# Respreading the conversion of the expert up-projection weights over the pipeline steps, and moving it within the scalar and vector engines' step bodies

A Trainium2 kernel in raw Bass, reviewed for correctness before it was run.

## The reference

~~~python
import numpy as np
import jax
import jax.numpy as jnp
def _softmax(x, axis=-1):
    return jax.nn.softmax(x, axis=axis)
def _gelu(x):
    return jax.nn.gelu(x, approximate=True)
def _silu(x):
    return jax.nn.silu(x)
def _sigmoid(x):
    return jax.nn.sigmoid(x)
def _layernorm(x, axis=-1, eps=1e-05):
    m = jnp.mean(x, axis=axis, keepdims=True)
    v = jnp.var(x, axis=axis, keepdims=True)
    return (x - m) / jnp.sqrt(v + eps)
def _scatter_add(tgt, idx, src, axis=0):
    return tgt.at[idx].add(src)
def _segment_sum(src, seg, n):
    return jax.ops.segment_sum(src, seg, n)
kernel_name = 'mk_xattn_ffn_d1_seqx_r8_cacaa6'
def setup_inputs(seed: int=0):
    np.random.seed(seed)
    _w = jnp.asarray
    def _rec_inputs():
        import jax
        import jax.numpy as jnp
        _rk = jax.random.key(seed)
        x = -0.0003929 + 0.9999 * jax.random.normal(jax.random.fold_in(_rk, 1), (128, 64, 128), jnp.float32)
        _lenS = 64 - jax.random.randint(jax.random.fold_in(_rk, 7), (128,), 0, max(1, 64 // 4) + 1, jnp.int32)
        _lenS2 = 64 - jax.random.randint(jax.random.fold_in(_rk, 8), (128,), 0, max(1, 64 // 4) + 1, jnp.int32)
        _ctx_1024P = jax.random.normal(jax.random.fold_in(_rk, 11), (128, 16, 128), jnp.float32)
        _ctx_1024c = jax.random.dirichlet(jax.random.fold_in(_rk, 511), 0.3 * jnp.ones((16,), jnp.float32), (128, 64))
        _ctx_1024t = jnp.einsum('bsk,bkd->bsd', _ctx_1024c, _ctx_1024P)
        _ctx_1024t = _ctx_1024t * jax.lax.rsqrt(jnp.mean(jnp.square(_ctx_1024t)) + 1e-12) * 0.953939
        ctx_1024 = 2.81802e-05 + 1.00001 * (_ctx_1024t + 0.3 * jax.random.normal(jax.random.fold_in(_rk, 611), (128, 64, 128), jnp.float32))
        return (x, ctx_1024)
    x, ctx_1024 = _rec_inputs()
    def _L0_xattn_setup():
        import jax, jax.numpy as jnp
        import numpy as np
        B_SZ, T_LEN, C_DIM = (4, 512, 128)
        def _wkv_scan(ek, v, ew):
            def step(carry, xt):
                A, Bd = carry
                ekt, vt = xt
                out = (A, Bd)
                A2 = ew * A + ekt * vt
                B2 = ew * Bd + ekt
                return ((A2, B2), out)
            init = (jnp.zeros_like(ek[:, 0]), jnp.zeros_like(ek[:, 0]))
            xs = (jnp.moveaxis(ek, 1, 0), jnp.moveaxis(v, 1, 0))
            _, (A, Bd) = jax.lax.scan(step, init, xs)
            return (jnp.moveaxis(A, 0, 1), jnp.moveaxis(Bd, 0, 1))
        def _birwkv(r, k, v, w, u):
            wc = w.reshape(-1)
            uc = u.reshape(-1)
            ew = jnp.exp(wc)
            ek = jnp.exp(k)
            Af, Bf = _wkv_scan(ek, v, ew)
            Ab, Bb = _wkv_scan(ek[:, ::-1], v[:, ::-1], ew)
            Ab = Ab[:, ::-1]
            Bb = Bb[:, ::-1]
            cur = jnp.exp(uc + k)
            wkv = (Af + Ab + cur * v) / (Bf + Bb + cur)
            return jax.nn.sigmoid(r) * wkv
        key = jax.random.key(seed)
        k1, k2, k3, k4, k5 = jax.random.split(key, 5)
        r = jax.random.normal(k1, (B_SZ, T_LEN, C_DIM), dtype=jnp.float32)
        k = jax.random.normal(k2, (B_SZ, T_LEN, C_DIM), dtype=jnp.float32)
        v = jax.random.normal(k3, (B_SZ, T_LEN, C_DIM), dtype=jnp.float32)
        w = -(0.3 + jax.random.uniform(k4, (1, 1, C_DIM), dtype=jnp.float32))
        u = jax.random.normal(k5, (1, 1, C_DIM), dtype=jnp.float32) * 0.1
        return {'r': r, 'k': k, 'v': v, 'w': w, 'u': u}
    _L0_xattn_all = _L0_xattn_setup()
    _L0_xattn_in = {k: v for k, v in _L0_xattn_all.items() if k in ('w', 'u')}
    del _L0_xattn_all
    def _L0_ffn_setup():
        import jax, jax.numpy as jnp
        import numpy as np
        D = 128
        E = 12
        HS = 2 * D
        HR = 3 * D
        TAU = 1.5
        def _geglu(h):
            a, g = jnp.split(h, 2, axis=-1)
            return a * jax.nn.gelu(g, approximate=False)
        key = jax.random.key(seed)
        ks = jax.random.split(key, 12)
        def xavier(k, shape):
            fan_in, fan_out = (shape[-2], shape[-1])
            lim = jnp.sqrt(6.0 / (fan_in + fan_out))
            return jax.random.uniform(k, shape, jnp.float32, -lim, lim)
        x = jax.random.normal(ks[0], (2, 128, D), jnp.float32)
        Ws1 = xavier(ks[1], (D, 2 * HS))
        bs1 = jnp.zeros((2 * HS,), jnp.float32)
        Ws2 = xavier(ks[2], (HS, D))
        bs2 = jnp.zeros((D,), jnp.float32)
        We1 = xavier(ks[3], (E, D, 2 * HR))
        be1 = jnp.zeros((E, 2 * HR), jnp.float32)
        We2 = xavier(ks[4], (E, HR, D))
        be2 = jnp.zeros((E, D), jnp.float32)
        Wr = xavier(ks[5], (D, E))
        br = jnp.zeros((E,), jnp.float32)
        return {'x': x, 'Ws1': Ws1, 'bs1': bs1, 'Ws2': Ws2, 'bs2': bs2, 'We1': We1, 'be1': be1, 'We2': We2, 'be2': be2, 'Wr': Wr, 'br': br}
    _L0_ffn_all = _L0_ffn_setup()
    _L0_ffn_in = {k: v for k, v in _L0_ffn_all.items() if k in ('Ws1', 'bs1', 'Ws2', 'bs2', 'We1', 'be1', 'We2', 'be2', 'Wr', 'br')}
    del _L0_ffn_all
    return {'x': x, 'ctx_1024': ctx_1024, 'L0_xattn_w': _L0_xattn_in['w'], 'L0_xattn_u': _L0_xattn_in['u'], 'L0_ffn_Ws1': _L0_ffn_in['Ws1'], 'L0_ffn_bs1': _L0_ffn_in['bs1'], 'L0_ffn_Ws2': _L0_ffn_in['Ws2'], 'L0_ffn_bs2': _L0_ffn_in['bs2'], 'L0_ffn_We1': _L0_ffn_in['We1'], 'L0_ffn_be1': _L0_ffn_in['be1'], 'L0_ffn_We2': _L0_ffn_in['We2'], 'L0_ffn_be2': _L0_ffn_in['be2'], 'L0_ffn_Wr': _L0_ffn_in['Wr'], 'L0_ffn_br': _L0_ffn_in['br']}
def reference(x, ctx_1024, L0_xattn_w, L0_xattn_u, L0_ffn_Ws1, L0_ffn_bs1, L0_ffn_Ws2, L0_ffn_bs2, L0_ffn_We1, L0_ffn_be1, L0_ffn_We2, L0_ffn_be2, L0_ffn_Wr, L0_ffn_br):
    import jax
    import jax.numpy as jnp
    def _L0_xattn_ref(r, k, v, w, u):
        import jax, jax.numpy as jnp
        import numpy as np
        B_SZ, T_LEN, C_DIM = (4, 512, 128)
        def _wkv_scan(ek, v, ew):
            def step(carry, xt):
                A, Bd = carry
                ekt, vt = xt
                out = (A, Bd)
                A2 = ew * A + ekt * vt
                B2 = ew * Bd + ekt
                return ((A2, B2), out)
            init = (jnp.zeros_like(ek[:, 0]), jnp.zeros_like(ek[:, 0]))
            xs = (jnp.moveaxis(ek, 1, 0), jnp.moveaxis(v, 1, 0))
            _, (A, Bd) = jax.lax.scan(step, init, xs)
            return (jnp.moveaxis(A, 0, 1), jnp.moveaxis(Bd, 0, 1))
        def _birwkv(r, k, v, w, u):
            wc = w.reshape(-1)
            uc = u.reshape(-1)
            ew = jnp.exp(wc)
            ek = jnp.exp(k)
            Af, Bf = _wkv_scan(ek, v, ew)
            Ab, Bb = _wkv_scan(ek[:, ::-1], v[:, ::-1], ew)
            Ab = Ab[:, ::-1]
            Bb = Bb[:, ::-1]
            cur = jnp.exp(uc + k)
            wkv = (Af + Ab + cur * v) / (Bf + Bb + cur)
            return jax.nn.sigmoid(r) * wkv
        return _birwkv(r, k, v, w, u)
    def _L0_ffn_ref(x, Ws1, bs1, Ws2, bs2, We1, be1, We2, be2, Wr, br):
        import jax, jax.numpy as jnp
        import numpy as np
        D = 128
        E = 12
        HS = 2 * D
        HR = 3 * D
        TAU = 1.5
        def _geglu(h):
            a, g = jnp.split(h, 2, axis=-1)
            return a * jax.nn.gelu(g, approximate=False)
        B, T, Dm = x.shape
        xf = x.reshape(-1, Dm)
        ys = _geglu(xf @ Ws1 + bs1) @ Ws2 + bs2
        logits = (xf @ Wr + br) / TAU
        top_val, top_idx = jax.lax.top_k(logits, 2)
        top_w = jax.nn.softmax(top_val, axis=-1)
        onehot = jax.nn.one_hot(top_idx, E, dtype=x.dtype)
        w = jnp.einsum('nke,nk->ne', onehot, top_w)
        h = jnp.einsum('nd,edh->enh', xf, We1) + be1[:, None, :]
        act = _geglu(h)
        yE = jnp.einsum('enh,ehd->end', act, We2) + be2[:, None, :]
        yr = jnp.einsum('end,ne->nd', yE, w)
        return (ys + yr).reshape(B, T, Dm)
    x = x + _L0_xattn_ref(_layernorm(x, axis=-1), ctx_1024, ctx_1024, L0_xattn_w, L0_xattn_u)
    x = x + _L0_ffn_ref(_layernorm(x, axis=-1), L0_ffn_Ws1, L0_ffn_bs1, L0_ffn_Ws2, L0_ffn_bs2, L0_ffn_We1, L0_ffn_be1, L0_ffn_We2, L0_ffn_be2, L0_ffn_Wr, L0_ffn_br)
    return x
_drawn_inputs = setup_inputs
def setup_inputs(seed=0):
    import zlib
    import numpy as np
    out = dict(_drawn_inputs(seed))
    spreads = {'L0_ffn_bs1': (0.0, 0.1),
     'L0_ffn_bs2': (0.0, 0.1),
     'L0_ffn_be1': (0.0, 0.1),
     'L0_ffn_be2': (0.0, 0.1),
     'L0_ffn_br': (0.0, 0.1)}
    factors = {'L0_xattn_u': 5.608}
    for name, (base, spread) in spreads.items():
        noise = np.random.default_rng([zlib.crc32(name.encode()), seed]).standard_normal(out[name].shape)
        drawn = base * np.exp(spread * noise) if base else spread * noise
        out[name] = jnp.asarray(drawn.astype(out[name].dtype))
    for name, factor in factors.items():
        out[name] = (out[name] * factor).astype(out[name].dtype)
    return out
~~~

## The kernel before

This version passed the check below.

Parts that the change does not touch are left out, as marked.

~~~python
from contextlib import ExitStack
import concourse.bass as bass
from concourse import mybir
ALU = mybir.AluOpType
ACT = mybir.ActivationFunctionType
AX = mybir.AxisListType
F32 = mybir.dt.float32
F16 = mybir.dt.float16
BF16 = mybir.dt.bfloat16
I32 = mybir.dt.int32
U32 = mybir.dt.uint32
PE = mybir.EngineType.PE
P = 128
EPS = 1e-5
TAU = 1.5
UP = 256.0
DOWN = 1.0 / UP
def xattn_ffn_kernel(nc, x, ctx_in, w, u, Ws1, bs1, Ws2, bs2, We1, be1, We2, be2, Wr, br, out):
    BATCH, T_LEN, C = x.shape
    E = Wr.shape[1]
    N = BATCH * T_LEN
    G = 1024
    J = G // P
    H = G // 2
    JH = H // P
    NG = N // G
    HS = Ws2.shape[0]
    HR = We2.shape[1]
    KS, KR = HS // P, HR // P
    S = 256
    NT = 2 * N // S + E - 1
    CAP = N + S
    ROW = P + 2
    W = 5
    PADROW = E * CAP
    NOWHERE = 1 << 20
    assert C == P and KR == 3 and KS == 2 and NG % 2 == 0 and E == 12 and H % T_LEN == 0
    xg_d = x.rearrange("b t c -> (b t) c").rearrange("(g j p) c -> g p j c", j=J, p=P)
    cg_d = ctx_in.rearrange("b t c -> (b t) c").rearrange("(g j p) c -> g p j c", j=J, p=P)
    og_d = out.rearrange("b t c -> (b t) c").rearrange("(g j p) c -> g p j c", j=J, p=P)
    sorted_d = nc.dram_tensor("sorted_rows", (E * CAP + S, ROW), F32, kind="Internal").ap()
    parts_d = nc.dram_tensor("bias_parts", (3, (E + 1) * C), BF16, kind="Internal").ap()
    y_d = nc.dram_tensor("expert_out", (2 * N, P), F32, kind="Internal").ap()
    yg_d = y_d.rearrange("(g j p k) c -> g p j (k c)", j=J, p=P, k=2)
    with ExitStack() as ctx:
        def sb(name, shape, dt):
            return ctx.enter_context(nc.sbuf_tensor(name, shape, dt))
        def ps(name, shape, dt):
            return ctx.enter_context(nc.psum_tensor(name, shape, dt))
        def sem(name):
            return ctx.enter_context(nc.semaphore(name))
        acc = sb("acc", [P, NG * J, C], F32)
        w1h = sb("w1h", [P, E * 2 * HR], F16)
        w1l = sb("w1l", [P, E * 2 * HR], F16)
# ... lines 55 to 63 left out
        NB = E * 2 * KR + 2 * KS + 2
        WROW, UROW = NB - 2, NB - 1
# ... lines 66 to 76 left out
        epsc = sb("epsc", [P, 1], F32)
        scale1 = sb("scale1", [P, NG * J], F32)
        bias1 = sb("bias1", [P, NG * J], F32)
        eidx = sb("eidx", [P, E], F32)
        ebase = sb("ebase", [P, E], F32)
# ... lines 82 to 130 left out
        b2t = hidw[0:E + 1, 2 * C:4 * C].bitcast(BF16)[:, 0:3 * C].rearrange("p (m c) -> p m c", m=3)
        batches = [(0, 1), (1, NG // 2), (NG // 2, NG)]
        tiles1 = [(b1 - b0) * J for b0, b1 in batches]
        first = [hidw[:, 4 * C + 13 * b0 * J:4 * C + 13 * b1 * J] for b0, b1 in batches]
        bns1 = [f[:, 0:6 * n].rearrange("p (t k) -> p t k", k=6) for f, n in zip(first, tiles1)]
        mv1 = [f[:, 6 * n:8 * n].rearrange("p (t k) -> p t k", k=2) for f, n in zip(first, tiles1)]
        lnl1, lng1, lnv1, lnm1, lnr1 = ([f[:, (8 + k) * n:(9 + k) * n] for f, n in zip(first, tiles1)] for k in range(5))
        assert NT <= P and 4 * C + 13 * NG * J <= 2 * KS * H
        ctw = ct[:, :, :, :].rearrange("p a j c -> p (a j c)")
        tin = ctw[:, 0:W * 2 * ROW].rearrange("p (s h r) -> p s h r", s=W, h=2)
# ... lines 141 to 218 left out
        upg_done = sem("upg_done")
        upa_done = sem("upa_done")
        gl_done = sem("gl_done")
        hid_done = sem("hid_done")
        yp_done = sem("yp_done")
        acc_done = sem("acc_done")
        whi_done = sem("whi_done")
        wlo_done = sem("wlo_done")
        cnt_done = sem("cnt_done")
        tab_step = sem("tab_step")
        tcol_done = sem("tcol_done")
        trow_done = sem("trow_done")
        tab_done = sem("tab_done")
        padded = sem("padded")
        t_in = [sem(f"t_in{k}") for k in range(W)]
        t_out = [sem(f"t_out{k}") for k in range(W)]
        txp_done = sem("txp_done")
        tx_done = sem("tx_done")
        tg_done = sem("tg_done")
        ta_done = sem("ta_done")
        tgl_done = sem("tgl_done")
        thid_done = sem("thid_done")
        typ_done = sem("typ_done")
        ty_done = sem("ty_done")
        y_in = [sem(f"y_in{k}") for k in range(2)]
        add1 = sem("add1")
        sum_done = sem("sum_done")
        out_done = sem("out_done")
        SW_LOADS, POOL_CONSTS, DVE_CONSTS, META, TABS = 16 * 10, 18, 11, 4, 4
        LNS = 7
        def grp(i, c):
            return 2 * i + c
        def turn(i, c):
            return i + c // 2 + 1
        def steps(eng, body):
            for i in range(2):
                body(i, 0)
                body(i, 1)
            with eng.Fori(2, NG // 2) as i:
                body(i, 0)
                body(i, 1)
            body(NG // 2, 0)
            body(NG // 2, 1)
        def stages(i, c):
            if isinstance(i, int):
                s = grp(i, c)
                return s < NG, 1 <= s <= NG, 2 <= s <= NG + 1, 3 <= s
            return True, True, True, True
        def experts(i, c):
            when = {0: (0, 1), 1: (2, 3), 2: (4, 5), 3: (6, 7), NG: (8, 9), NG + 1: (10, 11)}
            return when.get(grp(i, c), ()) if isinstance(i, int) else ()
        def ifat(eng, i, c, back, sm, value):
            if not isinstance(i, int) or grp(i, c) >= back:
                eng.wait_ge(sm, value)
        def alone(eng):
            eng.sem_inc(passed, 1)
        with nc.Block() as block:
            @block.sync
            def _(sp):
                def loads(i, c):
                    if not stages(i, c)[0]:
                        return
                    k, g = c % 2, grp(i, c)
                    ifat(sp, i, c, 2, ctxT_done, 2 * (g - 2) + 2)
                    sp.dma_start(ct[:, k, :, :], cg_d[g, :, :, :]).then_inc(ctx_ld[k], 16)
                def weights(i, c):
                    for e in experts(i, c):
                        if e >= 2:
                            sp.wait_ge(wlo_done, e - 1)
                        sp.dma_start(wst[:, e % 2, :], We1[e, :, :]).then_inc(w_ld[e % 2], 16)
                sp.dma_start(vrow[0:E * 2 * KR, :], be1.rearrange("e (k p) -> (e k) p", p=P)).then_inc(sw_in, 16)
                sp.dma_start(vrow[E * 2 * KR:WROW, :], bs1.rearrange("(k p) -> k p", p=P)).then_inc(sw_in, 16)
                sp.dma_start(vrow[WROW:UROW, :], w[0, :, :]).then_inc(sw_in, 16)
                sp.dma_start(vrow[UROW:NB, :], u[0, :, :]).then_inc(sw_in, 16)
                sp.dma_start(b2f[0:E, :], be2).then_inc(sw_in, 16)
                sp.dma_start(b2f[E:E + 1, :], bs2.rearrange("(a c) -> a c", a=1)).then_inc(sw_in, 16)
                sp.dma_start(brb[:, :], br.partition_broadcast(P)).then_inc(sw_in, 16)
                sp.dma_start(wrf[:, :], Wr).then_inc(sw_in, 16)
                sp.dma_start(s1f[:, :], Ws1).then_inc(sw_in, 16)
                sp.dma_start(s2[:, :, :], Ws2.rearrange("(k p) d -> p k d", p=P)).then_inc(sw_in, 16)
                def body(i, c):
                    loads(i, c)
                    if isinstance(i, int) and grp(i, c) in (0, 1):
                        for b in ((0, 1), (2,))[grp(i, c)]:
                            for g in range(*batches[b]):
                                sp.dma_start(acc[:, g * J:(g + 1) * J, :], xg_d[g, :, :, :]).then_inc(x_in[b], 16)
                    weights(i, c)
                    if isinstance(i, int) and grp(i, c) == 1:
                        sp.wait_ge(dve_const, DVE_CONSTS)
                        sp.dma_start(parts_d.rearrange("m (e c) -> e m c", c=C), b2t[:, :, :]).then_inc(parts_out, 16)
                        sp.wait_ge(pool_const, POOL_CONSTS)
                        sp.dma_start(sorted_d[PADROW:PADROW + S, :].rearrange("(h p) r -> p h r", p=P),
                                     pad[:, :, :]).then_inc(pad_out, 16)
                        sp.wait_ge(parts_out, 16)
                        sp.dma_start(b2s[:, :], parts_d).then_inc(parts_in, 16)
                    if isinstance(i, int) and grp(i, c) == 2:
                        sp.dma_start(w2[:, :, :], We2.rearrange("e (k p) d -> p (e k) d", p=P)).then_inc(w2_in, 16)
                steps(sp, body)
                sp.wait_ge(tab_done, 1)
# ... lines 318 to 326 left out
                for k in range(2):
                    sp.wait_ge(scat[k], 16 * 2 * J * (NG // 2))
            @block.gpsimd
            def _(pool):
# ... lines 331 to 363 left out
                def chain(sm, base, stat, guessed, v, m, r, guess, scale, bias, sign, free):
                    def small(n, out, in0, in1):
                        if not (isinstance(base, int) and base == 0 and n == 0):
                            pool.wait_ge(sm, base + n)
                            alone(pool)
# ... lines 369 to 391 left out
                def secondnorm(i, c):
# ... lines 393 to 398 left out
                    def free():
                        if not isinstance(i, int) or g >= 1:
                            pool.wait_ge(xn_done, g)
                            alone(pool)
# ... lines 403 to 423 left out
                def body(i, c):
                    begin, end, ffn, tail = stages(i, c)
                    if isinstance(i, int) and grp(i, c) == 0:
                        firstnorm(0)
# ... lines 428 to 437 left out
            def _(act):
# ... lines 439 to 451 left out
                def reciprocal(i, c, h):
                    n = 2 * grp(i, c) + h
                    act.wait_ge(den_done, n + 1)
                    if not (isinstance(i, int) and n == 0):
                        act.wait_ge(x2_done, n)
                    nc.scalar.activation(rcp[:, :], dens[:, :], ACT.Ln).then_inc(dln_done, 1)
# ... lines 458 to 465 left out
                def gelu(i, c, h, f):
                    n = 4 * grp(i, c) + 2 * h + f
                    act.wait_ge(upg_done, n + 1)
                    if not (isinstance(i, int) and n <= 1):
                        act.wait_ge(hid_done, n - 1)
                    nc.scalar.activation(gl[:, f, :], (p_g, p_ct)[f][:, :], ACT.Gelu, scale=DOWN,
# ... lines 472 to 482 left out
                def guess(i, c):
                    g = grp(i, c)
                    act.wait_ge(mv_done, g + 1)
                    ifat(act, i, c, 1, ln_step, LNS * g)
                    nc.scalar.activation(lnl[:, :], mv[:, :, 1], ACT.Ln, bias=epsc[:, 0:1]).then_inc(lnl_done, 1)
                    act.wait_ge(lnl_done, g + 1)
                    nc.scalar.activation(lng[:, :], lnl[:, :], ACT.Exp, scale=-0.5).then_inc(guess_done, 1)
                def weights(i, c):
                    for e in experts(i, c):
                        act.wait_ge(w_ld[e % 2], 16 * (e // 2 + 1))
                        nc.scalar.activation(w1h[:, e * 2 * HR:(e + 1) * 2 * HR], wst[:, e % 2, :], ACT.Copy,
                                             scale=UP).then_inc(whi_done, 1)
                def sigmoids(i, c):
                    k, g = c % 2, grp(i, c)
                    for b in range(3):
                        if isinstance(i, int) and g == batches[b][0]:
                            act.wait_ge(first_step, LNS * (b + 1))
                    ifat(act, i, c, 2, den_done, 2 * (g - 2) + 2)
                    alone(act)
                    for j in range(J):
                        ins = nc.scalar.activation(nsig[:, k, j, :], acc[:, g * J + j, :], ACT.Exp,
                                                   scale=scale1[:, bass.ds(g * J + j, 1)],
                                                   bias=bias1[:, bass.ds(g * J + j, 1)])
                    ins.then_inc(nsig_done, 1)
                def normed(i, c):
                    k, g = c % 2, grp(i, c)
                    act.wait_ge(ln_step, LNS * (g + 1))
                    ifat(act, i, c, 1, lo_done, g)
                    alone(act)
                    for j in range(J):
                        ins = nc.scalar.activation(xn[:, j, :], acc[:, g * J + j, :], ACT.Identity,
                                                   scale=lnscale[:, j:j + 1], bias=lnbias[:, j:j + 1])
                    ins.then_inc(xn_done, 1)
                def high(i, c):
                    k, g = c % 2, grp(i, c)
                    act.wait_ge(xn_done, g + 1)
                    ifat(act, i, c, 2, xTp_done, 2 * (g - 2) + 2)
                    ifat(act, i, c, 2, scat[k], 16 * 2 * J * (turn(i, c) - 1))
                    alone(act)
                    nc.scalar.activation(rows[:, k, :, 0, 0:C // 2].bitcast(F16), xn[:, :, :],
                                         ACT.Copy).then_inc(hi_done, 1)
                def body(i, c):
                    begin, end, ffn, tail = stages(i, c)
                    if end:
                        reciprocal(i, c - 1, 1)
                    if begin:
                        exps(i, c, 0)
                    if ffn:
                        outx(i, c - 2, 0)
                        outx(i, c - 2, 1)
                    if begin:
                        exps(i, c, 1)
                    if not begin:
                        weights(i, c)
                    if end:
                        guess(i, c - 1)
                    if isinstance(i, int) and grp(i, c) == 0:
                        firstguess(0)
                    if begin:
                        sigmoids(i, c)
                    if end:
                        normed(i, c - 1)
                    if end:
                        high(i, c - 1)
                    if ffn:
                        weigh(i, c - 2)
                    if begin:
                        reciprocal(i, c, 0)
                    if isinstance(i, int) and grp(i, c) in (0, 1):
                        firstguess(grp(i, c) + 1)
                    if ffn:
                        nc.scalar.preload_act_table_set("gelu_and_others")
                        gelu(i, c - 2, 0, 0)
                        gelu(i, c - 2, 0, 1)
                        gelu(i, c - 2, 1, 0)
                        gelu(i, c - 2, 1, 1)
                        if end:
                            nc.scalar.preload_act_table_set("natural_log_exp_and_others")
                    if begin:
                        weights(i, c)
                steps(act, body)
            @block.vector
            def _(dve):
                n = [0]
                def const(ins, wait=True):
                    n[0] += 1
                    ins.then_inc(dve_const, 1)
                    if wait:
                        dve.wait_ge(dve_const, n[0])
                dve.wait_ge(sw_in, SW_LOADS)
                dve.wait_ge(act_const, 4)
                dve.wait_ge(pool_const, POOL_CONSTS)
                const(nc.vector.tensor_copy(decay[:, :], ewu[:, 0:1].to_broadcast([P, 2 * H + 1])))
                const(nc.vector.memset(decay[:, 0:2 * H + 1:T_LEN], 0.0), False)
                const(nc.vector.tensor_scalar(diagu[:, :], identf[:, :], ewu[:, 1:2], None, ALU.mult), False)
                const(nc.vector.tensor_scalar(vup[:, :], vcol[:, :], UP, None, ALU.mult), False)
                const(nc.vector.scalar_tensor_tensor(s1l[:, :], s1f[:, :], UP, s1h[:, :], ALU.mult, ALU.subtract), False)
                const(nc.vector.scalar_tensor_tensor(wrl[:, :], wrf[:, :], UP, wrh[:, :], ALU.mult, ALU.subtract), False)
                const(nc.vector.tensor_scalar(b2r[:, :], b2f[:, :], UP, None, ALU.mult))
                const(nc.vector.tensor_copy(b2t[:, 0, :], b2r[:, :]))
                const(nc.vector.tensor_tensor(b2f[:, :], b2r[:, :], b2t[:, 0, :], ALU.subtract))
                const(nc.vector.tensor_copy(b2t[:, 1, :], b2f[:, :]))
                const(nc.vector.tensor_tensor(b2t[:, 2, :], b2f[:, :], b2t[:, 1, :], ALU.subtract))
                assert n[0] == DVE_CONSTS
                def ekv(i, c, h):
                    g = grp(i, c)
                    dve.wait_ge(ek_done, 2 * g + h + 1)
                    nc.vector.tensor_tensor(ek[:, c % 2, h, 0, :], ek[:, c % 2, h, 1, :], p_ct[:, :],
                                            ALU.mult).then_inc(ekv_done, 1)
                def scan(i, c, h):
                    g = grp(i, c)
                    dve.wait_ge(ekv_done, 2 * g + h + 1)
                    ifat(dve, i, c, 1, np_done, 2 * (g - 1) + h + 1)
                    src = ek[:, c % 2, h, :, :].rearrange("p v n -> p (v n)")
                    nc.vector.tensor_tensor_scan(fw[:, h, 1:2 * H + 1], decay[:, 0:2 * H], src, 0.0,
                                                 ALU.mult, ALU.add).then_inc(swept, 1)
                    nc.vector.tensor_tensor_scan(back(bw[:, h, 0:2 * H]), back(decay[:, 1:2 * H + 1]), back(src), 0.0,
                                                 ALU.mult, ALU.add).then_inc(swept, 1)
                def cutoff(i, c, h):
                    g = grp(i, c)
                    dve.wait_ge(swept, 4 * g + 2 * h + 2)
                    nc.vector.memset(fw[:, h, T_LEN:2 * H + 1:T_LEN], 0.0)
                    nc.vector.memset(bw[:, h, 0:2 * H:T_LEN], 0.0).then_inc(scan_done, 1)
                def back(a):
                    p, (_, m) = a.ap[0], a.ap[-1]
                    return bass.AP(a.tensor, a.offset + m - 1, [list(p), [-1, m]])
                def den(i, c, h):
                    k, g = c % 2, grp(i, c)
                    dve.wait_ge(dp_done, 2 * g + h + 1)
                    dve.wait_ge(nsig_done, g + 1)
                    if not (isinstance(i, int) and g == 0 and h == 0):
                        dve.wait_ge(x2_done, 2 * g + h)
                    nc.vector.scalar_tensor_tensor(dens[:, :], nsig[:, k, h * JH:(h + 1) * JH, :].rearrange("p j c -> p (j c)"),
# ... lines 616 to 721 left out
                def stats(i, c):
# ... lines 723 to 734 left out
                    ins.then_inc(mv_done, 1)
                def weights(i, c):
                    for e in experts(i, c):
                        dve.wait_ge(whi_done, e + 1)
# ... lines 739 to 745 left out
                def body(i, c):
                    begin, end, ffn, tail = stages(i, c)
                    s = grp(i, c)
                    if end:
                        quotient(i, c - 1, 1)
                    if begin:
                        ekv(i, c, 0)
                    if end:
                        refine(i, c - 1, 1)
                    if tail:
                        addffn(i, c - 3, 0)
                    if end:
                        add(i, c - 1, 1)
                        stats(i, c - 1)
                    if begin:
                        scan(i, c, 0)
                    if ffn:
                        logits(i, c - 2)
                    if begin:
                        cutoff(i, c, 0)
                    if isinstance(i, int) and s == 0:
                        firststats(0)
                    if ffn:
                        best(i, c - 2)
                    if begin:
                        ekv(i, c, 1)
                    if ffn:
                        which(i, c - 2)
                    if begin:
                        scan(i, c, 1)
                    if ffn:
                        assign(i, c - 2)
                    if begin:
                        cutoff(i, c, 1)
                        den(i, c, 0)
                    if isinstance(i, int) and s in (0, 1):
                        firststats(s + 1)
                    if ffn:
                        weigh(i, c - 2)
                    if end:
                        second(i, c - 1)
                    if begin:
                        quotient(i, c, 0)
                        refine(i, c, 0)
                        add(i, c, 0)
                    if tail and not begin:
                        addffn(i, c - 3, 1)
                    if isinstance(i, int) and s == NG + 1:
                        table()
                    if not begin:
                        weights(i, c)
                    if ffn:
                        geglu(i, c - 2, 0, 0)
                    if tail and begin:
                        addffn(i, c - 3, 1)
                    if ffn:
                        geglu(i, c - 2, 0, 1)
                    if begin:
                        den(i, c, 1)
                    if ffn:
                        geglu(i, c - 2, 1, 0)
                        geglu(i, c - 2, 1, 1)
                    if begin:
                        weights(i, c)
                def table():
                    n = [TABS * NG]
                    def link(ins):
                        n[0] += 1
                        ins.then_inc(tab_step, 1)
                        dve.wait_ge(tab_step, n[0])
                    def row(k):
                        return tab[:, k, :]
                    def col(k):
                        return tcol[:, k:k + 1]
                    dve.wait_ge(cnt_done, 1)
                    link(nc.vector.tensor_copy(counts[:, :], p_cnt))
                    nc.vector.tensor_tensor(padat[:, :], counts[0:1, :], ebase[0:1, :], ALU.add).then_inc(tab_done, 1)
                    link(nc.vector.tensor_scalar(tabi[:, 0, :], counts[:, :], float(S - 1), None, ALU.add))
                    link(nc.vector.tensor_scalar(tabi[:, 1, :], tabi[:, 0, :], S.bit_length() - 1, None,
                                                 ALU.logical_shift_right))
                    link(nc.vector.tensor_copy(row(0), tabi[:, 1, :]))
                    link(nc.vector.memset(row(2), 1.0))
                    link(nc.vector.tensor_tensor_scan(row(1), row(2), row(0), 0.0, ALU.mult, ALU.add))
                    link(nc.vector.tensor_tensor(row(3), row(1), row(0), ALU.subtract))
                    link(nc.vector.scalar_tensor_tensor(row(4), row(3), -float(S), ebase[:, :], ALU.mult, ALU.add))
                    link(nc.vector.tensor_scalar(row(5), row(1), tileno[:, 0:1], None, ALU.is_le))
                    link(nc.vector.tensor_reduce(col(2), row(5), AX.X, ALU.add))
                    link(nc.vector.tensor_scalar(row(2), eidx[:, :], col(2), None, ALU.is_equal))
                    link(nc.vector.tensor_tensor(row(3), row(2), row(4), ALU.mult))
                    link(nc.vector.tensor_reduce(col(3), row(3), AX.X, ALU.add))
                    link(nc.vector.scalar_tensor_tensor(col(4), tileno[:, :], float(S), col(3), ALU.mult, ALU.add))
                    link(nc.vector.tensor_scalar(col(5), tileno[:, :], -float(S), float(PADROW), ALU.mult, ALU.add))
                    link(nc.vector.tensor_scalar(col(0), col(2), float(E), None, ALU.is_ge))
                    link(nc.vector.scalar_tensor_tensor(col(1), col(5), col(0), col(4), ALU.mult, ALU.add))
                    nc.vector.tensor_scalar(col(0), col(2), float(E - 1), None, ALU.min).then_inc(tcol_done, 1)
                    dve.wait_ge(trow_done, 1)
                    for table_, a in ((tileE, 0), (tileR, P)):
                        nc.vector.tensor_copy(table_[:, :, 0:W], p_tile[:, a:a + NT].rearrange(
                            "p (r k) -> p r k", k=W)).then_inc(tab_done, 1)
                        nc.vector.tensor_copy(table_[:, 1:NT // W, W], p_tile[:, a + W - 1:a + NT - 1:W]).then_inc(tab_done, 1)
                    nc.vector.memset(tileE[:, 0, W:W + 1], 0).then_inc(tab_done, 1)
                steps(dve, body)
                for h in range(2):
                    addffn(NG // 2 - 1, 1, h)
            @block.tensor
            def _(pe):
                pe.wait_ge(sw_in, SW_LOADS)
                pe.wait_ge(pool_const, POOL_CONSTS)
                nc.tensor.transpose(p_vec, vrow[:, :], identf[0:NB, 0:NB]).then_inc(pe_const, 1)
                pe.wait_ge(act_const, 4)
                pe.wait_ge(dve_const, DVE_CONSTS)
                def ctxT(i, c, h):
                    k, g = c % 2, grp(i, c)
                    if h == 0:
                        pe.wait_ge(ctx_ld[k], 16 * turn(i, c))
                    if not (isinstance(i, int) and g == 0 and h == 0):
                        pe.wait_ge(ekv_done, 2 * g + h)
                    if h == 0:
# ... lines 864 to 867 left out
                def sums(i, c, h, v):
# ... lines 869 to 871 left out
                    pe.wait_ge(scan_done, n + 1)
                    if not (isinstance(i, int) and n == 0):
                        pe.wait_ge(used, n)
                    for j in range(JH):
# ... lines 876 to 882 left out
                def turnx(i, c, h):
                    k, g = c % 2, grp(i, c)
                    pe.wait_ge(lo_done, g + 1)
                    if not (isinstance(i, int) and g == 0 and h == 0):
                        pe.wait_ge(xT_done, 2 * g + h)
                    for l in range(2):
# ... lines 889 to 920 left out
                def upg(i, c, h, f):
# ... lines 922 to 924 left out
                    if f == 1 and h == 0:
                        pe.wait_ge(ekv_done, min(2 * (g + 2) + 2, 2 * NG) if isinstance(i, int) else 2 * (g + 2) + 2)
                    if not (isinstance(i, int) and n <= 1):
                        pe.wait_ge(gl_done, n - 1)
                    up((p_g, p_ct)[f], HS, i, c, h, f).then_inc(upg_done, 1)
                def upa(i, c, h, f):
                    g = grp(i, c)
                    n = 4 * g + 2 * h + f
                    pe.wait_ge(xT_done, 2 * g + h + 1)
                    if not (isinstance(i, int) and n == 0):
                        pe.wait_ge(hid_done, n)
                    up(p_a, 0, i, c, h, f).then_inc(upa_done, 1)
                def down(i, c, h):
                    g = grp(i, c)
                    pe.wait_ge(hid_done, 4 * g + 2 * h + 2)
                    if not (isinstance(i, int) and g == 0 and h == 0):
                        pe.wait_ge(acc_done, 2 * g + h)
                    for j in range(JH):
# ... lines 943 to 947 left out
                def body(i, c):
                    begin, end, ffn, tail = stages(i, c)
                    if isinstance(i, int) and grp(i, c) == 3:
                        pe.wait_ge(parts_in, 16)
                    if begin:
                        ctxT(i, c, 0)
                    if ffn:
# ... lines 955 to 957 left out
                    if ffn:
                        turnx(i, c - 2, 1)
                    if begin:
                        ctxT(i, c, 1)
                    if ffn:
# ... lines 963 to 965 left out
                    if tail:
                        down(i, c - 3, 1)
                    if begin:
                        sums(i, c, 0, 1)
                    if ffn:
                        prefix(i, c - 2)
                    if begin:
                        sums(i, c, 0, 0)
                    if ffn:
                        upg(i, c - 2, 0, 1)
                    if isinstance(i, int) and grp(i, c) == NG + 1:
                        table()
                    if begin:
                        sums(i, c, 1, 1)
                    if ffn:
                        upg(i, c - 2, 1, 0)
                    if begin:
                        sums(i, c, 1, 0)
                    if ffn:
# ... lines 985 to 988 left out
                def table():
                    pe.wait_ge(tab_step, TABS * NG)
                    nc.tensor.matmul(p_cnt, ones[:, :], hist[:, :], start=True, stop=True).then_inc(cnt_done, 1)
                    pe.wait_ge(tcol_done, 1)
# ... lines 993 to 996 left out
                for h in range(2):
                    down(NG // 2 - 1, 1, h)
        def tiles(eng, kind, table, low, high, body):
            def round_of(i, first, last):
# ... lines 1001 to 1015 left out
        with nc.Block() as block:
            @block.sync
            def _(sp):
                def body(i, c, row, first, last):
                    if not first:
                        sp.wait_ge(t_out[c], 32 * i)
                    sp.dma_start(tin[:, c, :, :], sorted_d[bass.ds(row[c], S), :].rearrange("(h p) r -> p h r", p=P)
# ... lines 1023 to 1025 left out
            def _(pe):
                def turnx(i, c):
                    t = W * i + c
                    pe.wait_ge(t_in[c % W], 16 * (i + c // W + 1))
                    if not (isinstance(i, int) and t == 0):
                        pe.wait_ge(tx_done, t)
                    for l in range(2):
# ... lines 1033 to 1037 left out
                def up(i, c, k, e, first):
                    t = W * i + c
                    if k == 0:
                        pe.wait_ge(tx_done, t + 1)
                    if not (first and c == 0):
                        pe.wait_ge(thid_done, KR * (t - 1) + k + 1)
                    xh, xl = txT[:, c, 0, :], txT[:, c, 1, :]
# ... lines 1045 to 1050 left out
                def down(i, c, e):
                    t = W * i + c
                    pe.wait_ge(thid_done, KR * t + KR)
                    if not (isinstance(i, int) and t == 0):
                        pe.wait_ge(ty_done, t)
                    for h in range(2):
# ... lines 1057 to 1062 left out
                def body(i, c, expert, first, last):
# ... lines 1064 to 1068 left out
                    up(i, c, 1, e, first)
                    if not (first and c == 0):
                        down(i, c - 1, expert[c - 1])
                    if not (last and c + 2 >= W):
                        turnx(i, c + 2)
                    up(i, c, 2, e, first)
# ... lines 1075 to 1078 left out
            def _(act):
                def outx(i, c, first):
                    t = W * i + c
                    act.wait_ge(txp_done, t + 1)
                    if not (first and c < W):
                        act.wait_ge(ta_done, KR * (t - W) + KR)
                    nc.scalar.activation(txT[:, c % W, :, :], p_tx[:, 0, 0:2 * S].rearrange("p (l n) -> p l n", l=2),
                                         ACT.Copy).then_inc(tx_done, 1)
                def body(i, c, expert, first, last):
# ... lines 1088 to 1091 left out
                    for k in range(KR):
                        act.wait_ge(tg_done, KR * t + k + 1)
                        if not (first and c == 0):
                            act.wait_ge(thid_done, KR * (t - 1) + k + 1)
                        alone(act)
                        nc.scalar.activation(tgl[:, k, :], p_tg[k][:, 0:S], ACT.Gelu, scale=DOWN,
                                             bias=vcol[:, bass.ds(e * (2 * KR) + KR + k, 1)]).then_inc(tgl_done, 1)
                        if k == 1 and not (last and c + 2 >= W):
                            outx(i, c + 2, first)
                tiles(act, mybir.EngineType.Activation, tileE, 0, E - 1, body)
            @block.vector
            def _(dve):
                def outy(i, c, first):
                    t = W * i + c
                    dve.wait_ge(typ_done, t + 1)
                    if not (isinstance(i, int) and t < W):
                        dve.wait_ge(t_out[c % W], 32 * (i + c // W))
                    for h in range(2):
# ... lines 1110 to 1112 left out
                def body(i, c, expert, first, last):
                    t, e = W * i + c, expert[c]
                    for k in range(KR):
                        dve.wait_ge(ta_done, KR * t + k + 1)
                        dve.wait_ge(tgl_done, KR * t + k + 1)
                        if not first:
                            dve.wait_ge(typ_done, t - W + 1)
                        nc.vector.scalar_tensor_tensor(thid[:, c, k, :], p_ta[k][:, 0:S],
                                                       vup[:, bass.ds(e * (2 * KR) + k, 1)], tgl[:, k, :],
                                                       ALU.add, ALU.mult).then_inc(thid_done, 1)
                        if k == 1 and not (first and c == 0):
                            outy(i, c - 1, first)
                    if last and c == W - 1:
# ... lines 1126 to 1144 left out
        with nc.Block() as block:
            @block.sync
            def _(sp):
                def load(i, c):
                    g = grp(i, c)
                    if not (isinstance(i, int) and g < 2):
                        sp.wait_ge(sum_done, g - 1)
                    sp.dma_start(ybuf[:, c % 2, :, :, :].rearrange("p j k c -> p j (k c)"),
# ... lines 1153 to 1158 left out
                load(0, 1)
                with sp.Fori(1, NG // 2) as i:
                    for c in range(2):
                        load(i, c)
                        store(i, c - 2)
                store(NG // 2 - 1, 0)
                store(NG // 2 - 1, 1)
                sp.wait_ge(out_done, 16 * NG)
            @block.vector
            def _(dve):
                with dve.Fori(0, NG // 2) as i:
                    for c in range(2):
                        g = grp(i, c)
# ... lines 1172 to 1176 left out
_INS = ['x', 'ctx_1024', 'L0_xattn_w', 'L0_xattn_u', 'L0_ffn_Ws1', 'L0_ffn_bs1', 'L0_ffn_Ws2', 'L0_ffn_bs2',
        'L0_ffn_We1', 'L0_ffn_be1', 'L0_ffn_We2', 'L0_ffn_be2', 'L0_ffn_Wr', 'L0_ffn_br']
def kernel(**inputs):
# ... lines 1180 to 1185 left out
    for name in _INS:
        a = _np.ascontiguousarray(inputs[name])
        arrays[f"in_{name}_dram"] = a
        args.append(nc.dram_tensor(f"in_{name}_dram", a.shape, _mybir.dt.from_np(a.dtype), kind="ExternalInput").ap())
    shape = inputs['x'].shape
    args.append(nc.dram_tensor("out_0_dram", shape, _mybir.dt.float32, kind="ExternalOutput").ap())
# ... lines 1192 to 1195 left out
~~~

## The change

The first-layer expert weights arrive in a two-slot staging buffer. The scalar engine splits off a scaled fp16 high half and the vector engine the low residue. The change takes one expert out of the first drain step and moves the work into steps 2 and 3, so that step 2 handles three experts and step NG only one. The scalar engine now does its share right after the second `exps` of every step where `begin` is true, and the vector engine does its share there between the geglu pieces, so that the conversions fill gaps in the middle of a step.

~~~diff
--- before.py
+++ after.py
@@ -264,9 +264,9 @@
                 s = grp(i, c)
                 return s < NG, 1 <= s <= NG, 2 <= s <= NG + 1, 3 <= s
             return True, True, True, True
         def experts(i, c):
-            when = {0: (0, 1), 1: (2, 3), 2: (4, 5), 3: (6, 7), NG: (8, 9), NG + 1: (10, 11)}
+            when = {0: (0, 1), 1: (2, 3), 2: (4, 5, 6), 3: (7, 8), NG: (9,), NG + 1: (10, 11)}
             return when.get(grp(i, c), ()) if isinstance(i, int) else ()
         def ifat(eng, i, c, back, sm, value):
             if not isinstance(i, int) or grp(i, c) >= back:
                 eng.wait_ge(sm, value)
@@ -531,10 +531,9 @@
                         outx(i, c - 2, 0)
                         outx(i, c - 2, 1)
                     if begin:
                         exps(i, c, 1)
-                    if not begin:
-                        weights(i, c)
+                    weights(i, c)
                     if end:
                         guess(i, c - 1)
                     if isinstance(i, int) and grp(i, c) == 0:
                         firstguess(0)
@@ -557,10 +556,8 @@
                         gelu(i, c - 2, 1, 0)
                         gelu(i, c - 2, 1, 1)
                         if end:
                             nc.scalar.preload_act_table_set("natural_log_exp_and_others")
-                    if begin:
-                        weights(i, c)
                 steps(act, body)
             @block.vector
             def _(dve):
                 n = [0]
@@ -797,17 +794,17 @@
                     if ffn:
                         geglu(i, c - 2, 0, 0)
                     if tail and begin:
                         addffn(i, c - 3, 1)
+                    if begin:
+                        weights(i, c)
                     if ffn:
                         geglu(i, c - 2, 0, 1)
                     if begin:
                         den(i, c, 1)
                     if ffn:
                         geglu(i, c - 2, 1, 0)
                         geglu(i, c - 2, 1, 1)
-                    if begin:
-                        weights(i, c)
                 def table():
                     n = [TABS * NG]
                     def link(ins):
                         n[0] += 1
~~~

## The check

The check is the build for the chip, then a run in the instruction-level simulator with its race detector on. The run must end, and the outputs must be finite and agree with the reference within bounds. The ways it can end:

A. it passes
B. a data race: two accesses to the same memory (SBUF, PSUM or DRAM) that nothing orders, a PSUM bank conflict among them
C. a semaphore race: a wait that different increments can meet, or an increment or clear that is not ordered with a wait and can change what the wait sees
D. deadlock or hang: instructions wait on each other for ever, whether the build finds the cycle, the simulator stops, or the run times out
E. NaN or inf turns up in an output or on the way
F. wrong values: finite, but they differ from the reference by more than the check allows
G. a read of memory that was never written or still holds another tile's data, or an access out of bounds
H. the build refuses the kernel: no space, an operand or instruction that the hardware rules do not allow, or a check of the builder such as low-precision accumulation
I. the chip stops the program with an error

## The review, before the run

With NG = 8 the steps are groups 0 to 3, a loop over 4 to 7, then 8 and 9. `experts` returns nothing inside the loop. The new table still covers experts 0 to 11 once each, in ascending order, and all three engines read the same table.

**Staging buffer `wst`, two slots, `e % 2`.**
- The sync engine fills a slot after `sp.wait_ge(wlo_done, e - 1)`, so expert e needs expert e-2 finished on the vector engine.
- The scalar engine reads it after `act.wait_ge(w_ld[e % 2], 16 * (e // 2 + 1))`.
- The vector engine reads it after `dve.wait_ge(whi_done, e + 1)`. Its `wlo_done` increment is in lines left out, but `e - 1` only makes sense as one per expert.
- Overwriting a slot is therefore ordered after both readers, and no data race on `wst` is visible.

**Where each free slot comes from.**
- Step 0: experts 0 and 1 need no wait.
- Step 1: experts 2 and 3 need `wlo_done` 1 and 2, both from step 0.
- Step 3: experts 7 and 8 need 6 and 7, from step 2.
- Step 8: expert 9 needs 8, from step 3.
- Step 9: experts 10 and 11 need 9 and 10, from steps 3 and 8.
- Step 2: experts 4 and 5 need 3 and 4, from step 1. Expert 6 needs `wlo_done >= 5`, which is expert 4, converted in step 2 itself.

Step 2 is the only place where a slot must turn over within one step. Three experts share two slots, so the scalar engine cannot finish its `weights` call until the vector engine has been through part of its own.

**Order inside step 2 (begin, end and ffn all true).**
- Scalar: `exps(i, c, 1)`, `weights` (4, 5, 6), `guess`, `sigmoids`, `normed`, `high`, `weigh`, `reciprocal`, gelus.
- Vector: `den(i, c, 0)`, `weigh`, `second`, `quotient`, `refine`, `add`, `geglu(i, c - 2, 0, 0)`, then `weights`.

The waits close a cycle:
1. Scalar, expert 6: `w_ld[0] >= 16 * 4 = 64`. Only loads 0, 2 and 4 have been issued on that slot, giving 48.
2. Sync, load of expert 6: `wlo_done >= 5`. The count is 4 after experts 0 to 3.
3. The fifth increment comes from vector `weights` in step 2, which lies behind `den(i, c, 0)` in the same stream.
4. `den` has `dve.wait_ge(nsig_done, g + 1)` with g = 2, so 3. `sigmoids` increments `nsig_done` once per group. Group 2's increment is in scalar step 2, behind `weights`.

The scalar engine waits for sync, sync for vector, and vector for scalar. A second cycle lies behind it: `geglu(…, 0, 0)` also precedes the vector `weights` and consumes a gelu that the scalar engine issues later in the step.

Each engine runs its own instruction stream and synchronises only through semaphores (the Trainium skill, "Trainium Architecture — The Big Picture"), so nothing can step past a wait. The debugging-hangs page names an unsatisfiable set of semaphore waits as a usual cause of a kernel hang.

The old scalar position, after the gelus, would have tolerated three experts: neither engine would then hold back anything the other needs before its `weights`. The early position would tolerate two. The combination does not work.

**Found safe.**
- Steps 0 and 1: the scalar `weights` depend only on loads freed by an earlier step.
- Steps 8 and 9: `begin` is false, so the scalar and vector positions are unchanged.
- `w1h` slices are disjoint per expert, and each has one writer.
- `ACT.Copy` is a filler function in every table set, so leaving the section after the table preload is harmless.
- Arithmetic, shapes, dtypes and allocations are unchanged.

The place that deserves the least trust is `2: (4, 5, 6)` taken together with the scalar `weights(i, c)` before `sigmoids`.

Chances: A 2%, B 1%, C 1%, D 94%, E 0.5%, F 0.5%, G 0.5%, H 0.5%, I 0%.

Forecast: D

## The result

The version deadlocked.

~~~text
DeadlockException: Deadlock detected!
simulate(): machine quiescent with 41 timeline(s) still parked — deadlock:
  core 0 I-2065: parked on SemWait { wait: SyncWait { sync_type: semaphore, id: 142, ant_name: Some("nsig_done"), wait_mode: sem_ge_imm, wait_value: Some(3), wait_reg: None }, receive_overhead_ns: 11 }
  core 0 I-3289: parked on DeviceAcquire { device: Engine { engine: PE, component: WAIT_STAGE }, role: OTHER, parts: DeviceParts { mask: 65535, mode: 0 } }
  core 0 I-3289: parked on SemWait { wait: SyncWait { sync_type: semaphore, id: 131, ant_name: Some("den_done"), wait_mode: sem_ge_imm, wait_value: Some(5), wait_reg: None }, receive_overhead_ns: 29 }
  core 0 I-3290: parked on DeviceAcquire { device: Engine { engine: PE, component: WAIT_STAGE }, role: OTHER, parts: DeviceParts { mask: 65535, mode: 0 } }
  core 0 I-3291: parked on DeviceAcquire { device: Engine { engine: PE, component: WAIT_STAGE }, role: OTHER, parts: DeviceParts { mask: 65535, mode: 0 } }
  core 0 I-3292: parked on DeviceAcquire { device: Engine { engine: PE, component: WAIT_STAGE }, role: OTHER, parts: DeviceParts { mask: 65535, mode: 0 } }
  core 0 I-3293: parked on DeviceAcquire { device: Engine { engine: PE, component: WAIT_STAGE }, role: OTHER, parts: DeviceParts { mask: 65535, mode: 0 } }
  core 0 I-3294: parked on DeviceAcquire { device: Engine { engine: PE, component: WAIT_STAGE }, role: OTHER, parts: DeviceParts { mask: 65535, mode: 0 } }
  core 0 I-3295: parked on DeviceAcquire { device: Engine { engine: PE, component: WAIT_STAGE }, role: OTHER, parts: DeviceParts { mask: 65535, mode: 0 } }
  core 0 I-3296: parked on DeviceAcquire { device: Engine { engine: PE, component: WAIT_STAGE }, role: OTHER, parts: DeviceParts { mask: 65535, mode: 0 } }
  core 0 I-3297: parked on DeviceAcquire { device: Engine { engine: PE, component: ISSUE_QUEUE }, role: OTHER, parts: DeviceParts { mask: 65535, mode: 0 } }
  core 0 I-367: parked on SemWait { wait: SyncWait { sync_type: semaphore, id: 139, ant_name: Some("guess_done"), wait_mode: sem_ge_imm, wait_value: Some(2), wait_reg: None }, receive_overhead_ns: 8 }
  core 0 I-91: parked on SemWait { wait: SyncWait { sync_type: semaphore, id: 165, ant_name: Some("wlo_done"), wait_mode: sem_ge_imm, wait_value: Some(5), wait_reg: None }, receive_overhead_ns: 0 }
  core 0 I-986: parked on SemWait { wait: SyncWait { sync_type: semaphore, id: 112, ant_name: Some("w_ld0"), wait_mode: sem_ge_imm, wait_value: Some(64), wait_reg: None }, receive_overhead_ns: 8 }
[cut]
~~~

## The repair

A later version passed the same check. Against the failing version:

~~~diff
--- before.py
+++ after.py
@@ -259,19 +259,19 @@
                 body(i, 1)
             body(NG // 2, 0)
             body(NG // 2, 1)
         def stages(i, c):
             if isinstance(i, int):
                 s = grp(i, c)
                 return s < NG, 1 <= s <= NG, 2 <= s <= NG + 1, 3 <= s
             return True, True, True, True
         def experts(i, c):
-            when = {0: (0, 1), 1: (2, 3), 2: (4, 5, 6), 3: (7, 8), NG: (9,), NG + 1: (10, 11)}
+            when = {0: (0, 1), 1: (2, 3), 2: (4, 5), 3: (6, 7), NG: (8, 9), NG + 1: (10, 11)}
             return when.get(grp(i, c), ()) if isinstance(i, int) else ()
         def ifat(eng, i, c, back, sm, value):
             if not isinstance(i, int) or grp(i, c) >= back:
                 eng.wait_ge(sm, value)
         def alone(eng):
             eng.sem_inc(passed, 1)
         with nc.Block() as block:
             @block.sync
             def _(sp):
@@ -790,23 +790,22 @@
                     if isinstance(i, int) and s == NG + 1:
                         table()
                     if not begin:
                         weights(i, c)
                     if ffn:
                         geglu(i, c - 2, 0, 0)
                     if tail and begin:
                         addffn(i, c - 3, 1)
                     if begin:
+                        den(i, c, 1)
                         weights(i, c)
                     if ffn:
                         geglu(i, c - 2, 0, 1)
-                    if begin:
-                        den(i, c, 1)
                     if ffn:
                         geglu(i, c - 2, 1, 0)
                         geglu(i, c - 2, 1, 1)
                 def table():
                     n = [TABS * NG]
                     def link(ins):
                         n[0] += 1
                         ins.then_inc(tab_step, 1)
                         dve.wait_ge(tab_step, n[0])
~~~

## Which parts matter

Each of these was run through the same check:

- only the part of the repair at lines 268 to 268 (from `when = {0: (0, 1), 1: (2, 3), 2: (4, 5, 6), 3: (7, 8), NG: (9,), NG + `) of the failing version: passed the check
- only the part of the repair at lines 799 to 799 (from `weights(i, c)`) of the failing version: failed with a data race ("RaceCondition: Single-core race (core 0) / WRITE(dens) without proper synchronization with prior op WRITE(dens) which is DVE instruction #91, but this WRITE is only synchronized with DVE instructions through #90. / Prior Instruction I-1835 : DVE TensorScalarPtr wait:S[x2_done]>=1 out=[dt.float32@dens_set:[[512, 128], [1, 512]]] in=[dt.float32@nsig_set+512:[[2048, 128], [1, 512]], 1, dt.float32@p_den_set:[[512, 128], [1, 512]]] op0=AluOpType.add reverse0=False op1=AluOpType.mult reverse1=False apply_transpose=False is_tensor_scalar_addr=False is_scalar_te")
- only the part of the repair at lines 802 to 803 (from `if begin:`) of the failing version: deadlocked, as before

## Why

**The fault.** Two edits meet in step 2. The table now reads `2: (4, 5, 6)`, and the scalar body calls `weights(i, c)` unconditionally, before `guess` and `sigmoids`. The staging buffer `wst` has two slots, chosen by `e % 2`, so the third expert of a step must reuse the slot of the first.

**Order in step 2, from the code:**
- Sync loads expert 4 on `sp.wait_ge(wlo_done, e - 1)` with value 3, and expert 5 with value 4. Experts 0 to 3 were converted in steps 0 and 1, so both proceed. Expert 6 needs `wlo_done` at 5, which is the residue of expert 4.
- Scalar runs `exps(i, c, 1)` and then `weights`. Experts 4 and 5 need 48 on their slots. Expert 6 needs `16 * (e // 2 + 1)`, which is 64 on slot 0, where loads 0, 2 and 4 give only 48. It stops there. `guess(i, c - 1)` and `sigmoids(i, c)` stand later in its stream.
- Vector reaches `den(i, c, 0)` before its own `weights(i, c)`. With g = 2, `dve.wait_ge(nsig_done, g + 1)` asks for 3. The third increment comes from the `sigmoids` that scalar has not reached.

So scalar waits for sync's load of expert 6. Sync waits for vector's residue of expert 4. Vector waits for scalar's `sigmoids` of group 2.

The report shows all three edges: `w_ld0` at 64, `wlo_done` at 5 and `nsig_done` at 3. Two other parked waits are downstream. `guess_done` at 2 is the guess for group 1, behind scalar's `weights`. `den_done` at 5 on PE counts through group 2, half 0, the `den` on which vector is stopped.

**What removes it.** The repair's table line is enough: alone it passed the check. With two experts in each entry, expert e needs `wlo_done` at `e - 1`:
- step 2 needs 3 and 4, from step 1;
- step 3 needs 5 and 6, from step 2;
- step 8 needs 7 and 8, from step 3;
- step 9 needs 9 and 10, from step 8.

No slot turns over within one step, so the edge from sync to the same step's vector work is gone. This is a cure, and the early scalar position stays.

**What has nothing to do with it.** Moving `den(i, c, 1)` ahead of the vector `weights` is not needed. Its two halves were also run singly, and neither tests the original cycle cleanly:
- The inserted call alone leaves the old call in place, so `den(i, c, 1)` is issued twice in each step where `begin` is true. The checker reports two unsynchronised writes of `dens`. The prior instruction waits for `x2_done>=1`, and `2 * g + h` is 1 for group 0, half 1, so this appears in step 0, before step 2 matters.
- The removal alone drops `den(i, c, 1)` while `begin` is true. It deadlocked, but its message is not shown. By the code, `reciprocal(i, c - 1, 1)` in step 1 would wait for `den_done` at 2, whose second increment came from the removed call, so that run may stop for its own reason.

**Not settled.** What the `den` move gains is not shown. Keeping three experts with the scalar `weights` back after the gelus and the vector `weights` back at the end of its body would, by the order of the code, also break the cycle; that is not run.

## On a chip

It would hang on a chip: the code makes three instruction streams wait on semaphores that only each other can raise. The Trainium skill's "Debugging Trainium Hangs" names an unsatisfiable set of semaphore waits as a usual cause of a kernel hang; when the execution timeout passes, the runtime reports `NRT_TIMEOUT` or status 1204.

## The review in hindsight

The review named the cause and the letter. The step that decided it was listing, per expert, the `wlo_done` count and the step that supplies it. That left one entry, expert 6, supplied by its own step. It then placed each engine's `weights` against the waits around it. The values it worked out, 64 on slot 0, 5 on `wlo_done` and 3 on `nsig_done`, are the ones in the report.

Its remark that "The early position would tolerate two" was borne out by the run with only the table line restored. Its claim that the old scalar position would have tolerated three was not run, and by the code it also needs the vector `weights` behind `geglu(i, c - 2, 0, 1)`, as in the old vector position. With the vector `weights` left before `geglu(i, c - 2, 0, 1)`, `gelu(i, c - 2, 1, 1)` in step 2 waits for `hid_done` at 2, which that `geglu` would raise, while the vector `weights` waits for `whi_done` from the scalar `weights` behind the gelus. It did not list `guess`, also held behind the scalar `weights`, among the things other engines need; the report shows a waiter on `guess_done`, but that is a consequence and changes nothing.

## What to carry to other kernels

When work is redistributed over the steps of a software pipeline, compare the items per step with the slots of the staging buffer. An item beyond the slot count makes the producer wait until an item of the same step has been consumed.

Then write down, for each engine in that step, what stands before and after the waiting call. If a consumer's release stands behind a wait on something that the blocked engine issues later, the step cannot finish. Moving a call earlier in one engine's stream and giving it one more item should be checked together: here the early call with two items per step passed, and with three it deadlocked.
